# A change to a kernel

A Trainium2 kernel in raw Bass. Each change is traced through the code before it is run; then its result is given, and at the end why.

## The inputs

From the reference program:

~~~python
kernel_name = 'mk_decoder_preln_d2_seqx_r8_a91ad9'
~~~

The reference program's inputs, by name, type and shape:

~~~text
x: float32 [4, 256, 256]
itok_BxS_13_99985: int32 [4, 256]
ctx_2048: float32 [4, 256, 256]
L0_attn_Wq: float32 [256, 256]
L0_attn_bq: float32 [256]
L0_attn_Wk: float32 [64, 256]
L0_attn_bk: float32 [64]
L0_attn_Wv: float32 [64, 256]
L0_attn_bv: float32 [64]
L0_attn_Wo: float32 [256, 256]
L0_attn_bo: float32 [256]
L0_ffn_gate_w: float32 [8, 256]
L0_ffn_w1: float32 [8, 256, 352]
L0_ffn_w2: float32 [8, 176, 256]
L0_ffn_sw1: float32 [176, 256]
L0_ffn_sw2: float32 [176, 256]
L0_ffn_sw3: float32 [256, 176]
L1_attn_in_proj_w: float32 [2112, 256]
L1_attn_conv1d_weight: float32 [1536, 1, 4]
L1_attn_conv1d_bias: float32 [1536]
L1_attn_z_bias: float32 [512]
L1_attn_D: float32 [64]
L1_attn_out_proj_w: float32 [256, 512]
L1_ffn_gate_weight: float32 [8, 256]
L1_ffn_gate_up_weights: float32 [8, 352, 256]
L1_ffn_down_weights: float32 [8, 256, 176]
L1_ffn_shared_gate_up: float32 [704, 256]
L1_ffn_shared_down: float32 [256, 352]
~~~

## The kernel

This version passes the check below. Parts that the changes do not touch are left out, as marked.

~~~python
from contextlib import ExitStack
import numpy as np
import concourse.bass as bass
from concourse import mybir
ALU = mybir.AluOpType
ACT = mybir.ActivationFunctionType
AX = mybir.AxisListType
F32 = mybir.dt.float32
BF16 = mybir.dt.bfloat16
I32 = mybir.dt.int32
U32 = mybir.dt.uint32
P = 128
B, L, D = 4, 256, 256
TOK = B * L
NT = L // P
KD = D // P
EPS = 1e-5
NH, HD = 16, 16
NKV = 4
QSCALE = HD ** -0.5
NEG = -1e30
SLOTS = 6
KQ = SLOTS * HD
VW = 32
VOCAB, E0 = 12500, 4
PER_EXPERT = VOCAB // E0
NE, FE = 8, 176
HALF = TOK // 2
TH = HALF // P
ROUTED = NE * FE // P
SHARED = {"C": 2, "F": 3}
WCOLS = KD * 2 * P + D
DI, NS, NG, NV = 512, 64, 8, 64
PV = DI // NV
CONV = DI + 2 * NG * NS
CT = CONV // P
KS = 4
NB = 12
HG = 4
NHG = NV // HG
RR = 3 + 3 * HG
RA = HG // 2 * 3 * NHG
def schedule(stages):
    steps = []
    after = {s: stages[i + 1] if i + 1 < len(stages) else None for i, s in enumerate(stages)}
    def norm(s, b):
        if after[s] is not None:
            steps.append(("ln", after[s], b))
    def turn(s, b):
        if s is not None and s != "E":
            steps.append(("lt", s, b))
# ... lines 52 to 55 left out
    for s in stages:
        steps.append(("switch", s, 0))
        nxt = after[s]
# ... lines 59 to 110 left out
        elif s in "CF":
# ... lines 112 to 125 left out
        elif s == "D":
            def prep(u):
                return [("dz", s, u), ("dt", s, u), ("acum", s, u), ("at", s, u), ("xt", s, u)]
            for i in range(CT // 2):
                steps.append(("din", s, (0, i)))
            steps.extend(prep(0))
            steps.append(("cb", s, 0))
            while late:
                turn(*late.pop(0))
            for u in range(B * NT):
                b, c = divmod(u, NT)
                ahead = []
                if b + 1 < B:
                    ahead += [("din", s, (b + 1, 3 * c + i)) for i in range(3)]
                if u + 1 < B * NT:
                    ahead += prep(u + 1)
                cut = -(-len(ahead) // 4)
                for q in range(4):
                    steps.append(("ssd", s, (u, q)))
                    steps.extend(ahead[q * cut:(q + 1) * cut])
                if u + 1 < B * NT:
                    steps.append(("cb", s, u + 1))
                steps.append(("state", s, u))
                steps.append(("dy", s, u))
                if c == NT - 1:
                    norm(s, b)
                    if b:
                        turn(nxt, b - 1)
            late.append((nxt, B - 1))
    return steps
def number(steps):
    at = {r: {} for r in "TVAOGWY"}
    def fill(ring, *key):
        at[ring][key] = len(at[ring])
    for kind, s, i in steps:
        if kind in ("lt", "m_t", "gate", "cw_t", "acum", "at", "dy"):
# ... lines 162 to 191 left out
        if kind in ("b_y", "moe_y"):
# ... lines 193 to 203 left out
        if kind == "ssd":
            for k in range(4):
                fill("A", kind, s, i[0], 4 * i[1] + k)
# ... lines 207 to 216 left out
def decoder(nc, A, out, stages="ABCDEF"):
    steps = schedule(stages)
    at = number(steps)
    with ExitStack() as ctx:
        def sb(name, shape, dt=F32):
            return ctx.enter_context(nc.sbuf_tensor("s_" + name, shape, dt))
        def ps(name):
            return ctx.enter_context(nc.psum_tensor(name, [P, 512], F32))
        def sem(name):
            return ctx.enter_context(nc.semaphore(name))
        bank = [ps(f"bank{i}") for i in range(8)]
        V = bank[0:2]
        AR = [bank[2], bank[3], bank[6]]
        O = bank[4:6]
        T = bank[7]
        G = bank[0:4]
        CW = bank[4]
        Y = bank[5:7]
# ... lines 235 to 242 left out
        ident = sb("ident", [P, P])
        identb = sb("identb", [P, P], BF16)
        masks = sb("masks", [P, 2 * P], BF16)
        maskt = sb("maskt", [P, P], BF16)
        ctxn = sb("ctxn", [P, B * NT, D])
        wqkv = sb("wqkv", [P, KD, 384])
        wo = sb("wo", [P, KD, D])
# ... lines 250 to 252 left out
        ctxT = sb("ctxT", [P, E0, KD, D])
        mask = sb("mask", [P, E0, TOK], BF16)
        NW = 3
        wmoe = sb("wmoe", [P, NW, WCOLS])
# ... lines 257 to 274 left out
        ARENA = 23600
        arena = sb("arena", [P, ARENA])
        at_ = [0]
        def cut(words, dt=F32, parts=P):
            a = arena[0:parts, at_[0]:at_[0] + words]
            at_[0] += words
            assert at_[0] <= ARENA, at_
            return a if dt is F32 else a.bitcast(dt)
        QT = cut(2 * NH * L // 2, BF16).rearrange("p (c h q) -> p c h q", c=2, h=NH)
        KT = cut(2 * NH * L // 2, BF16).rearrange("p (c h q) -> p c h q", c=2, h=NH)
# ... lines 285 to 290 left out
        MT = cut(L // 2, BF16, 2 * NH)
        NPT = 4
        PT = cut(NPT * 512).rearrange("p (c n) -> p c n", c=NPT)
# ... lines 294 to 301 left out
        NA = 3
# ... lines 303 to 307 left out
        NRAW = 2
# ... lines 309 to 311 left out
        zs = cut(2 * DI).rearrange("p (c n) -> p c n", c=2)
# ... lines 313 to 316 left out
        AT = cut(2 * P // 2, BF16, RA).rearrange("p (i s) -> p i s", i=2)
        nAT = cut(2 * P // 2, BF16, RA).rearrange("p (i s) -> p i s", i=2)
        rows_s = cut(NHG * HG * P // 2, BF16, RR).rearrange("p (j g s) -> p j g s", j=HG, g=NHG)
        rows_z = cut(NHG * P // 2, BF16, RR).rearrange("p (g z) -> p g z", g=NHG)
        Xt = cut(2 * DI).rearrange("p (c n) -> p c n", c=2)
        Bt = cut(DI)
        XD = cut(DI)
        Du = cut(2 * DI).rearrange("p (c n) -> p c n", c=2)
        CBs = cut(NG * P).rearrange("p (g s) -> p g s", g=NG)
        NM = 3
        M = cut(NM * 512).rearrange("p (c n) -> p c n", c=NM)
        stt = cut(NG // 2 * NS).rearrange("p (g n) -> p g n", g=NG // 2)
        yo = cut(DI)
        yf = cut(DI)
        yfT = cut(DI).rearrange("p (k q) -> p k q", k=DI // P)
        def sems(names):
            return [sem(n) for n in names.split()]
        x_in, const_in, attn_in, ctx_in, tok_in, gate_in, mix_in, hot_in = sems(
            "x_in const_in attn_in ctx_in tok_in gate_in mix_in hot_in")
# ... lines 336 to 338 left out
        t_full, t_read, v_full, v_read, a_full, a_read, o_read = sems(
            "t_full t_read v_full v_read a_full a_read o_read")
# ... lines 341 to 351 left out
        ap_ready, decin_ready, dec_ready, rows_landed = sems("ap_ready decin_ready dec_ready rows_landed")
        du_ready, xd_ready, m_ready, m_used, yf_ready = sems("du_ready xd_ready m_ready m_used yf_ready")
# ... lines 354 to 356 left out
        def ln_index(s, b):
            return first[s] * B + b
        def attn_index(s, b):
            return attns.index(s) * B + b
        def xn_of(s, b):
            if s == "E":
                k = sum(t < s for t in turned) % 2
                return xnT[:, k].rearrange("p k t -> p (k t)").rearrange("p (n d) -> p n d", d=D)[:, NT * b:NT * b + NT, :]
            return xn[:, ln_index(s, b) % 2]
        def xnT_of(s):
            return xnT[:, turned.index(s) % 2]
        def added(s, b):
            if s in "AE":
                return attn_added, attn_index(s, b) + 1
            if s in "BCF":
                return y_read, at["Y"][s, b] + 1
            return v_read, at["V"]["dy", s, NT * b + 1] + 1
        def previous(s):
            return added(stages[first[s] - 1], B - 1)
        def on_pool(pair):
            return False
        def ssd_on_pool(hg):
            return hg % 4 == 3
# ... lines 380 to 382 left out
        def row(name, n):
            return A[name].rearrange("(a n) -> a n", a=1).to_broadcast([P, n])
        block = ctx.enter_context(nc.Block())
        m_pool = sem("m_pool")
        def g_other(s):
            return sum(k[0] == "b_h" for k in at["G"])
        def conv(eng, e, s, i, ready):
            b, j = i
            n = b * (CT // 2) + j
            r = raw[:, n % NRAW]
            eng.wait_ge(a_read, at["A"]["din", s, b, j] + 1)
            if b >= 2:
                eng.wait_ge(v_read, at["V"]["dy", s, NT * (b - 2) + 1] + 1)
# ... lines 396 to 408 left out
        def conv_index(i):
            b, j = i
            mine = [on_pool(q) == on_pool(j) for q in range(CT // 2)]
            return b * sum(mine) + sum(mine[:j])
        def decayed(eng, e, s, i, mine):
            u, q = i
            for hg in range(4 * q, 4 * q + 4):
                if ssd_on_pool(hg) != mine:
                    continue
                k = NHG * u + hg
                if hg < 4:
                    eng.wait_ge(v_read, at["V"]["cb", s, u, 1] + 1)
                eng.wait_ge(a_read, at["A"]["ssd", s, u, hg] + 1)
                m = M[:, k % NM, :].rearrange("p (h z) -> p h z", h=HG)
                e.tensor_tensor(m, m, CBs[:, hg // (NV // NG):NG:NG // HG, :],
                                ALU.mult).then_inc(m_sem(hg), 1)
        def m_sem(hg):
            return m_pool if ssd_on_pool(hg) else m_ready
        def m_value(u, hg):
            mine = [ssd_on_pool(q) == ssd_on_pool(hg) for q in range(NHG)]
            return u * sum(mine) + sum(mine[:hg + 1])
        def silu(act, a, s, m):
            b, j = divmod(m, CT // 2)
            act.wait_ge(conv_pool if on_pool(j) else conv_dve, KS * (conv_index((b, j)) + 1))
            v = xs[:, b % 2, 2 * j:2 * j + 2, :]
            a.activation(v, v, ACT.Silu).then_inc(xs_ready, 1)
        def moe_half(s, hf):
            return 2 * (s == "F" and "C" in first) + hf
        def stage_of(ring, key):
            return key[0] if ring == "Y" else key[1]
        def w_all(s):
            return 2 * (SHARED[s] + ROUTED)
        def stack_end(k, t):
            s = attns[k // B]
            return at["A"]["stack_t", s, k % B, t, 2 if s == "A" else 3]
        @block.sync
        def _(sp):
# ... lines 446 to 464 left out
            for kind, s, i in steps:
# ... lines 466 to 477 left out
                elif kind == "switch" and s == "D":
                    if first[s]:
                        sp.wait_ge(*previous(s))
                    sp.dma_start(rows_s[3:RR, :, :, :], A["onehot"]).then_inc(hot_in, 16)
                    sp.dma_start(rows_z[0:3, :, :], A["ones3"]).then_inc(hot_in, 16)
                elif kind == "moe" and i[1] < SHARED[s] + ROUTED:
                    k = at["G"]["moe", s, i[0], i[1]] - g_other(s)
                    if k >= NW:
                        sp.wait_ge(w_used, k - NW + 1)
                    sp.dma_start(wmoe[:, k % NW, :], A["w" + s][i[1]]).then_inc(w_in[k % NW], 16)
                elif kind == "at":
                    sp.wait_ge(t_read, at["T"]["at", s, i] + 1)
                    if i:
                        sp.wait_ge(a_full, at["A"]["ssd", s, i - 1, NHG - 1] + 1)
                    for j in range(HG):
                        h = 3 * NHG * (j % 2)
                        sp.dma_start(rows_s[0:3, j, :, :], AT[h:h + 3 * NHG, j // 2, :]).then_inc(rows_landed, 16)
                    for h in range(2):
                        sp.dma_start(rows_z[3 + 6 * h:9 + 6 * h, :, :], nAT[:, h, :]).then_inc(rows_landed, 16)
# ... lines 497 to 503 left out
        def _(pool):
            g = nc.gpsimd
            own = [0]
            def link(ins):
                own[0] += 1
                ins.then_inc(pl, 1)
                pool.wait_ge(pl, own[0])
            link(g.memset(mhalf[:, :], -0.5))
            for kind, s, i in steps:
# ... lines 513 to 553 left out
                elif kind == "switch" and s == "D":
                    if first[s]:
                        pool.wait_ge(*previous(s))
                    g.memset(raw[:, :, :, 0:KS - 1], 0.0).then_inc(raw_cleared, 1)
                    pool.wait_ge(raw_cleared, 1)
                elif kind == "din" and on_pool(i[1]):
                    conv(pool, g, s, i, conv_pool)
# ... lines 561 to 573 left out
                elif kind == "xt":
# ... lines 575 to 577 left out
                    if i >= 2:
                        pool.wait_ge(yf_ready, i - 1)
                    g.tensor_tensor(Du[:, c, :].rearrange("p (h w) -> p h w", w=PV),
                                    Xt[:, c, :].rearrange("p (h w) -> p h w", w=PV),
                                    dtb[:, c, 7, :].unsqueeze(2).to_broadcast([P, NV, PV]), ALU.mult).then_inc(du_ready, 1)
                    if c == 0:
                        pool.wait_ge(dec_ready, i + 1)
# ... lines 585 to 592 left out
        def _(act):
            a = nc.scalar
            own = [0]
            def link(ins):
                own[0] += 1
                ins.then_inc(ac, 1)
                act.wait_ge(ac, own[0])
            def start(s):
                if first[s]:
                    act.wait_ge(*previous(s))
            for kind, s, i in steps:
# ... lines 604 to 628 left out
                elif kind == "pv":
# ... lines 630 to 633 left out
                    if p >= NPT:
                        kk, jj = divmod(p - NPT, NB)
                        act.wait_ge(pv_used, 8 * kk + 1 + (jj if jj < 4 else 4 + (jj - 4) // 2))
                    a.activation(PT[:, p % NPT, :], AR[n % 3][:, :], ACT.Exp).then_inc(a_read, 1)
                elif kind == "y_t":
                    b, q = i
# ... lines 640 to 687 left out
                elif kind == "dz":
                    if i % NT == 0:
                        silu(act, a, s, i // NT * (CT // 2) + CT // 2 - 1)
                    act.wait_ge(t_full, at["T"]["dz", s, i] + 1)
                    if i >= 2:
                        act.wait_ge(du_ready, i - 1)
                    a.copy(dtb[:, i % 2, 0, :], T[:, 0:NV]).then_inc(t_read, 1)
                    act.wait_ge(v_read, at["V"]["dz", s, i] + 1)
                    if i >= 2:
# ... lines 697 to 718 left out
                elif kind == "xt":
                    n = at["A"]["xt", s, i, 0]
                    act.wait_ge(a_full, n + 1)
                    if i >= 2:
                        act.wait_ge(m_used, NHG * (i - 1))
                        act.wait_ge(du_ready, i - 1)
                    a.copy(Xt[:, i % 2, :], AR[n % 3][:, :]).then_inc(a_read, 1)
                    if i % 2 == 0:
                        n = at["A"]["xt", s, i, 1]
                        act.wait_ge(a_full, n + 1)
                        if i:
                            act.wait_ge(t_full, at["T"]["state", s, i - 2] + 1)
                        a.copy(Bt, AR[n % 3][:, :]).then_inc(a_read, 1)
                elif kind == "ssd":
                    u, q = i
                    for hg in range(4 * q, 4 * q + 4):
                        n = at["A"]["ssd", s, u, hg]
                        k = NHG * u + hg
                        act.wait_ge(a_full, n + 1)
                        if k >= NM:
                            act.wait_ge(m_used, k - NM + 1)
                        a.activation(M[:, k % NM, :], AR[n % 3][:, :], ACT.Exp).then_inc(a_read, 1)
                elif kind == "state" and i % 2 == 0:
                    act.wait_ge(t_full, at["T"]["state", s, i] + 1)
                    if i:
                        act.wait_ge(v_full, at["V"]["state", s, i - 1, 1] + 1)
                    a.copy(stt[:, :, :], T[:, 0:NG // 2 * NS].rearrange("p (g n) -> p g n", g=NG // 2)).then_inc(t_read, 1)
                elif kind == "dy":
                    act.wait_ge(t_full, at["T"]["dy", s, i] + 1)
                    if i:
                        act.wait_ge(v_full, at["V"]["dy", s, i - 1] + 1)
                    a.copy(yfT[:, :, :], T[:, :].rearrange("p (k q) -> p k q", k=DI // P)).then_inc(t_read, 1)
        @block.tensor
        def _(pe):
            mm = nc.tensor.matmul
            tr = nc.tensor.transpose
            def t_bank(*key):
                if at["T"][key]:
                    pe.wait_ge(t_read, at["T"][key])
                return T
            def v_bank(*key):
                n = at["V"][key]
                if n >= 2:
                    pe.wait_ge(v_read, n - 1)
                return V[n % 2]
            def a_bank(*key):
                n = at["A"][key]
                if n >= 3:
                    pe.wait_ge(a_read, n - 2)
                return AR[n % 3]
            def o_bank(*key):
                n = at["O"][key]
                if n >= 2:
                    pe.wait_ge(o_read, n - 1)
                return O[n % 2]
            def scan(s, u, hg):
                pe.wait_ge(m_sem(hg), m_value(u, hg))
                k = NHG * u + hg
                bk = O[at["O"]["ssd", s, u] % 2]
                for h in range(HG):
                    head = NHG * h + hg
                    ins = mm(bk[:, head * PV:(head + 1) * PV], M[:, k % NM, h * P:(h + 1) * P],
                             Xt[:, u % 2, head * PV:(head + 1) * PV], start=True, stop=True)
                ins.then_inc(m_used, 1)
            pe.wait_ge(const_in, 64)
            for kind, s, i in steps:
                if kind == "switch":
# ... lines 786 to 799 left out
                    if s == "D":
                        pe.wait_ge(mix_in, 96)
                        pe.wait_ge(hot_in, 32)
# ... lines 803 to 884 left out
                    def values(j):
                        q, h4 = (0, j) if j < 4 else (1, j - 4)
                        kept = [12 * ka + j] if q == 0 else [12 * ka + 4 + 2 * h4, 12 * ka + 5 + 2 * h4]
                        bk = O[at["O"]["pv", s, i, q] % 2]
                        if h4 == 0:
                            o_bank("pv", s, i, q)
                        pe.wait_ge(a_read, at["A"]["pv", s, i, j if q == 0 else 5 + 2 * h4] + 1)
                        for kt in range(q + 1):
                            for h in range(4 * h4, 4 * h4 + 4):
                                g = h // (NH // NKV) if s == "A" else h
                                c32 = slice(VW * (h % 4), VW * (h % 4) + VW)
                                ins = mm(bk[c32, h4 * P:(h4 + 1) * P], vaug[:, ka % 3, kt, g, :],
                                         PT[:, kept[kt] % NPT, (h % 4) * P:(h % 4 + 1) * P],
                                         start=(kt == 0), stop=(kt == q), skip_group_check=True)
                        ins.then_inc(pv_used, 1)
# ... lines 900 to 906 left out
                elif kind == "y_t":
# ... lines 908 to 1046 left out
                elif kind == "cb":
                    b, c = divmod(i, NT)
                    for par in range(2):
                        bk = v_bank("cb", s, i, par)
                        rows = slice(NS * par, NS * par + NS)
                        for g2_ in range(NG // 2):
                            ins = mm(bk[:, g2_ * P:(g2_ + 1) * P], xs[rows, b % 2, 4 + g2_, c * P:(c + 1) * P],
                                     xs[rows, b % 2, 8 + g2_, c * P:(c + 1) * P], start=True, stop=True)
                        ins.then_inc(v_full, 1)
                elif kind == "ssd":
                    u, q = i
                    if q == 0:
                        pe.wait_ge(rows_landed, 16 * 6 * (u + 1))
                        o_bank("ssd", s, u)
                        pe.wait_ge(a_read, at["A"]["xt", s, u, 0] + 1)
                    for hg in range(4 * q, 4 * q + 4):
                        bk = a_bank("ssd", s, u, hg)
                        mm(bk[:, :], identb[:, :], maskt[:, :].unsqueeze(1).to_broadcast([P, HG, P]),
                           start=True, stop=False, skip_group_check=True)
                        mm(bk[:, :], rows_z[:, hg, :], rows_s[:, :, hg, :], start=False, stop=True,
                           skip_group_check=True).then_inc(a_full, 1)
                        if hg:
                            scan(s, u, hg - 1)
                    if q == 3:
                        scan(s, u, NHG - 1)
# ... lines 1072 to 1080 left out
                elif kind == "state":
                    b = i // NT
                    pe.wait_ge(t_read, at["T"]["state", s, i - 1] + 1)
                    for par in range(2):
                        bk = v_bank("state", s, i, par)
                        rows = slice(NS * par, NS * par + NS)
                        for g2_ in range(NG // 2):
                            ins = mm(bk[:, g2_ * NS:(g2_ + 1) * NS], xs[rows, b % 2, 8 + g2_, P:L], stt[rows, g2_, :],
                                     start=True, stop=True)
                        ins.then_inc(v_full, 1)
                elif kind == "dy":
                    bk = t_bank("dy", s, i)
                    pe.wait_ge(yf_ready, i + 1)
                    for k in range(DI // P):
                        ins = tr(bk[:, k * P:(k + 1) * P], yf[:, k * P:(k + 1) * P], ident[:, :])
                    ins.then_inc(t_full, 1)
                    bk = v_bank("dy", s, i)
                    pe.wait_ge(t_read, at["T"]["dy", s, i] + 1)
# ... lines 1099 to 1102 left out
        def _(dve):
            v = nc.vector
            own = [0]
            def link(ins):
                own[0] += 1
                ins.then_inc(dv, 1)
                dve.wait_ge(dv, own[0])
            dve.wait_ge(x_in, 64)
            for kind, s, i in steps:
# ... lines 1112 to 1181 left out
                elif kind == "y_t":
# ... lines 1183 to 1331 left out
                elif kind == "cb":
                    if i:
                        dve.wait_ge(m_pool, m_value(i - 1, NHG - 1))
                    for par in range(2):
                        n = at["V"]["cb", s, i, par]
                        dve.wait_ge(v_full, n + 1)
                        v.tensor_copy(CBs[:, par:NG:2, :], V[n % 2][:, :].rearrange("p (g s) -> p g s", g=NG // 2)
                                      ).then_inc(v_read, 1)
                elif kind == "ssd":
                    decayed(dve, v, s, i, False)
                elif kind == "state" and i % 2 == 1:
                    dve.wait_ge(dec_ready, i + 1)
                    for par in range(2):
# ... lines 1345 to 1348 left out
                        for g_ in range(NG // 2):
                            ins = v.tensor_tensor(o4[:, g_], V[n % 2][:, g_ * NS:(g_ + 1) * NS].rearrange("p (h w) -> p h w", w=PV),
                                                  e4[:, g_].unsqueeze(2).to_broadcast([P, NG, PV]), ALU.mult)
                        ins.then_inc(v_read, 1)
                elif kind == "dy":
                    b, c = divmod(i, NT)
                    n = at["O"]["ssd", s, i]
                    dve.wait_ge(m_used, NHG * (i + 1))
                    dve.wait_ge(du_ready, i + 1)
                    dve.wait_ge(zs_ready, i + 1)
                    if i:
                        dve.wait_ge(t_full, at["T"]["dy", s, i - 1] + 1)
                    v.tensor_tensor(yf, O[n % 2][:, :], Du[:, c, :], ALU.add).then_inc(o_read, 1)
                    dve.wait_ge(o_read, n + 1)
                    if c:
                        dve.wait_ge(v_read, at["V"]["state", s, i, 1] + 1)
                        link(v.tensor_tensor(yf, yf, yo, ALU.add))
                    v.tensor_tensor(yf, yf, zs[:, c, :], ALU.mult).then_inc(yf_ready, 1)
                    n = at["V"]["dy", s, i]
                    dve.wait_ge(v_full, n + 1)
                    v.tensor_tensor(x[:, i, :], x[:, i, :], V[n % 2][:, 0:D], ALU.add).then_inc(v_read, 1)
def layouts(inp):
    bf = np.dtype("bfloat16")
    f = {k: np.asarray(v) for k, v in inp.items()}
    def rows(w):
        return np.ascontiguousarray(w.reshape(-1, P, w.shape[1]).transpose(1, 0, 2))
# ... lines 1375 to 1388 left out
    def tiles(gate, up, down, n):
        pad = n * P - gate.shape[1]
        gate, up = (np.pad(w, ((0, 0), (0, pad))).reshape(KD, P, n, P) for w in (gate, up))
        down = np.pad(down, ((0, pad), (0, 0))).reshape(n, P, D)
        gu = np.stack([gate, up], 3).transpose(2, 1, 0, 3, 4).reshape(n, P, 2 * KD * P)
        return np.concatenate([gu, down], 2)
    def cat(w):
        return w.transpose(1, 0, 2).reshape(D, NE * FE)
# ... lines 1397 to 1414 left out
    turn = np.tile(np.cos(theta) + np.sin(theta), (1, 2)).astype(np.float32)
    arrays["rope"] = np.ascontiguousarray(np.concatenate([np.tile(turn * np.float32(QSCALE), (1, NH)), np.tile(turn, (1, NKV))],
                                                         1).reshape(NT, P, -1).transpose(1, 0, 2))
    expert = (np.arange(ROUTED * P) // FE).reshape(ROUTED, P)
    arrays["sel"] = np.tile(expert[None] == np.arange(NE)[:, None, None], (3, 1, 1)).astype(bf)
    arrays["iota"] = np.tile(np.arange(NE, dtype=np.float32), (P, 1))
    arrays["tri"] = np.stack([-(i[:, None] <= i[None, :]).astype(np.float32), -np.ones((P, P), np.float32)], 1)
    arrays["onehot"] = np.tile(np.repeat(np.eye(HG), 3, 0)[:, :, None, None], (1, 1, NHG, P)).astype(bf)
    arrays["ones3"] = np.ones((3, NHG, P)).astype(bf)
    return arrays
def kernel(**inputs):
    import concourse.bacc as bacc
    from concourse.bass_utils import run_bass_kernel_spmd
    nc = bacc.Bacc("TRN2", target_bir_lowering=False, num_devices=1)
    arrays = layouts(inputs)
    args = {n: nc.dram_tensor(f"in_{n}", a.shape, mybir.dt.from_np(a.dtype), kind="ExternalInput").ap()
            for n, a in arrays.items()}
    out = nc.dram_tensor("out_x", (B, L, D), F32, kind="ExternalOutput").ap()
    decoder(nc, args, out)
    r = run_bass_kernel_spmd(nc, [{f"in_{n}": a for n, a in arrays.items()}], core_ids=[0])
    return r.results[0]["out_x"]
~~~

## The check

Each version is built for the chip and then run in the instruction-level simulator with its race detector on. The run must end, and the outputs must be finite and agree with the reference within bounds. A version can fail by a data race, a semaphore race, a deadlock, NaN or inf, wrong values, a read of memory that it has not written, or a refusal by the build. The simulator fills memory that was never written with NaN and refuses most reads of bytes that still belong to an earlier tile. The race detector takes semaphore waits and drains, with what follows from them, as order. Queue order serves between TensorE's matmuls and transposes, except in the row-tile case below; on another engine it does not order a compute instruction's write after an earlier compute instruction's read, whatever the distance. It also counts as data races, when nothing orders them, two engines on one PSUM bank and 32-partition quadrant, reads included; two matmuls from different row tiles of one tiling mode into one bank and quadrant; and two Pool instructions in which different Q7 cores both read or both write the same 16 partitions, the cores being counted from each operand's start partition. A wait on an engine's compute instruction covers its earlier compute instructions. Most reads of SBUF or PSUM bytes last written under another tensor's name are refused, padding included.

## Change 1, to the kernel above

~~~diff
--- before.py
+++ after.py
@@ -29,6 +29,7 @@
 TH = HALF // P
 ROUTED = NE * FE // P
 SHARED = {"C": 2, "F": 3}
+EARLY = KD * (384 + D) + E0 * KD * D + E0 * TOK // 2
 WCOLS = KD * 2 * P + D
 DI, NS, NG, NV = 512, 64, 8, 64
 PV = DI // NV
@@ -38,6 +39,7 @@
 NB = 12
 HG = 4
 NHG = NV // HG
+LAG = 2
 RR = 3 + 3 * HG
 RA = HG // 2 * 3 * NHG
 def schedule(stages):
@@ -124,33 +126,43 @@
                     norm(s, b)
                     late.append((nxt, b))
         elif s == "D":
-            def prep(u):
-                return [("dz", s, u), ("dt", s, u), ("acum", s, u), ("at", s, u), ("xt", s, u)]
+            steps.append(("dz", s, 0))
             for i in range(CT // 2):
                 steps.append(("din", s, (0, i)))
-            steps.extend(prep(0))
-            steps.append(("cb", s, 0))
+                if i < 3:
+                    steps.append((("dt", "acum", "at")[i], s, 0))
             while late:
                 turn(*late.pop(0))
-            for u in range(B * NT):
+            steps.append(("zs", s, 0))
+            steps.append(("xt", s, 0))
+            steps.append(("cb", s, 0))
+            units = B * NT
+            for u in range(units + 1):
                 b, c = divmod(u, NT)
-                ahead = []
-                if b + 1 < B:
-                    ahead += [("din", s, (b + 1, 3 * c + i)) for i in range(3)]
-                if u + 1 < B * NT:
-                    ahead += prep(u + 1)
-                cut = -(-len(ahead) // 4)
-                for q in range(4):
-                    steps.append(("ssd", s, (u, q)))
-                    steps.extend(ahead[q * cut:(q + 1) * cut])
-                if u + 1 < B * NT:
-                    steps.append(("cb", s, u + 1))
-                steps.append(("state", s, u))
-                steps.append(("dy", s, u))
-                if c == NT - 1:
-                    norm(s, b)
-                    if b:
-                        turn(nxt, b - 1)
+                beside = {}
+                if u:
+                    beside[LAG] = [("y_t", s, u - 1)]
+                    beside[LAG + 1] = [("dy_t", s, u - 1)]
+                    beside[LAG + 3] = [("dy", s, u - 1)]
+                if u < units:
+                    beside.setdefault(1, []).append(("state", s, u))
+                if u < units and b + 1 < B:
+                    for i in range(3):
+                        beside.setdefault(4 * i + 1, []).append(("din", s, (b + 1, 3 * c + i)))
+                if u + 1 < units:
+                    for hg, kind in ((4, "dz"), (5, "dt"), (8, "acum"), (10, "at"), (11, "zs"), (13, "xt"), (14, "cb")):
+                        beside.setdefault(hg, []).append((kind, s, u + 1))
+                for hg in range(NHG if u < units else LAG + 4):
+                    if u < units:
+                        steps.append(("ssd", s, (u, hg)))
+                    elif hg == 0:
+                        steps.append(("ssd_end", s, units))
+                    steps.extend(beside.get(hg, []))
+                if c == 0 and b:
+                    norm(s, b - 1)
+                    if b > 1:
+                        turn(nxt, b - 2)
+            turn(nxt, B - 2)
             late.append((nxt, B - 1))
     return steps
 def number(steps):
@@ -158,7 +170,7 @@
     def fill(ring, *key):
         at[ring][key] = len(at[ring])
     for kind, s, i in steps:
-        if kind in ("lt", "m_t", "gate", "cw_t", "acum", "at", "dy"):
+        if kind in ("lt", "m_t", "gate", "cw_t", "acum", "at", "dy_t"):
             fill("T", kind, s, i)
         if kind == "dz":
             fill("V", kind, s, i)
@@ -202,8 +214,7 @@
             for par in range(2):
                 fill("V", kind, s, i, par)
         if kind == "ssd":
-            for k in range(4):
-                fill("A", kind, s, i[0], 4 * i[1] + k)
+            fill("A", kind, s, *i)
             if i[1] == 0:
                 fill("O", kind, s, i[0])
         if kind == "state" and i % 2 == 0:
@@ -245,13 +256,14 @@
         masks = sb("masks", [P, 2 * P], BF16)
         maskt = sb("maskt", [P, P], BF16)
         ctxn = sb("ctxn", [P, B * NT, D])
-        wqkv = sb("wqkv", [P, KD, 384])
-        wo = sb("wo", [P, KD, D])
+        early = sb("early", [P, EARLY])
+        wqkv = early[:, 0:KD * 384].rearrange("p (k n) -> p k n", k=KD)
+        wo = early[:, KD * 384:KD * (384 + D)].rearrange("p (k n) -> p k n", k=KD)
         bqkv = sb("bqkv", [P, 384])
         bo = sb("bo", [P, D])
         rope = sb("rope", [P, NT, 320])
-        ctxT = sb("ctxT", [P, E0, KD, D])
-        mask = sb("mask", [P, E0, TOK], BF16)
+        ctxT = early[:, KD * (384 + D):KD * (384 + D) + E0 * KD * D].rearrange("p (e k d) -> p e k d", e=E0, k=KD)
+        mask = early[:, EARLY - E0 * TOK // 2:].bitcast(BF16).rearrange("p (e t) -> p e t", e=E0)
         NW = 3
         wmoe = sb("wmoe", [P, NW, WCOLS])
         gatew = sb("gatew", [P, 2, KD, NE])
@@ -272,7 +284,7 @@
         zb = sb("zb", [P, DI])
         dskip = sb("dskip", [P, NV])
         tri = sb("tri", [P, 2, P])
-        ARENA = 23600
+        ARENA = 27200
         arena = sb("arena", [P, ARENA])
         at_ = [0]
         def cut(words, dt=F32, parts=P):
@@ -316,14 +328,21 @@
         ap_ = cut(3 * NV // 2, BF16).rearrange("p (j m g) -> p j m g", j=HG, m=3)
         AT = cut(2 * P // 2, BF16, RA).rearrange("p (i s) -> p i s", i=2)
         nAT = cut(2 * P // 2, BF16, RA).rearrange("p (i s) -> p i s", i=2)
-        rows_s = cut(NHG * HG * P // 2, BF16, RR).rearrange("p (j g s) -> p j g s", j=HG, g=NHG)
-        rows_z = cut(NHG * P // 2, BF16, RR).rearrange("p (g z) -> p g z", g=NHG)
+        RS, RZ = NHG * HG * P // 2, NHG * P // 2
+        rows_s = [a.rearrange("p (j g s) -> p j g s", j=HG, g=NHG)
+                  for a in (cut(RS, BF16, RR), early[0:RR, 0:RS].bitcast(BF16))]
+        rows_z = [a.rearrange("p (g z) -> p g z", g=NHG)
+                  for a in (cut(RZ, BF16, RR), early[0:RR, RS:RS + RZ].bitcast(BF16))]
+        XS = NHG * P
+        xsp = [a.rearrange("p (g h j q w) -> p g h j q w", g=HG, h=NHG // HG, j=HG, w=PV)
+               for a in (cut(XS), wmoe[:, :, :].rearrange("p n w -> p (n w)")[:, 0:XS])]
+        ys = cut(DI)
         Xt = cut(2 * DI).rearrange("p (c n) -> p c n", c=2)
         Bt = cut(DI)
         XD = cut(DI)
         Du = cut(2 * DI).rearrange("p (c n) -> p c n", c=2)
-        CBs = cut(NG * P).rearrange("p (g s) -> p g s", g=NG)
-        NM = 3
+        CBs = cut(2 * NG * P).rearrange("p (c g s) -> p c g s", c=2, g=NG)
+        NM = 4
         M = cut(NM * 512).rearrange("p (c n) -> p c n", c=NM)
         stt = cut(NG // 2 * NS).rearrange("p (g n) -> p g n", g=NG // 2)
         yo = cut(DI)
@@ -350,6 +369,7 @@
         zs_ready, nab_ready, u_ready, w_ready, ln_ready, dt_ready = sems(
             "zs_ready nab_ready u_ready w_ready ln_ready dt_ready")
         ap_ready, decin_ready, dec_ready, rows_landed = sems("ap_ready decin_ready dec_ready rows_landed")
+        xsp_ready = sem("xsp_ready")
         du_ready, xd_ready, m_ready, m_used, yf_ready = sems("du_ready xd_ready m_ready m_used yf_ready")
         first = {s: i for i, s in enumerate(stages)}
         turned = [s for s in stages if s != "E"]
@@ -392,7 +412,7 @@
             r = raw[:, n % NRAW]
             eng.wait_ge(a_read, at["A"]["din", s, b, j] + 1)
             if b >= 2:
-                eng.wait_ge(v_read, at["V"]["dy", s, NT * (b - 2) + 1] + 1)
+                eng.wait_ge(v_read, at["V"]["state", s, NT * (b - 2) + 1, 1] + 1)
             for k in range(KS):
                 for h in range(2):
                     ct = 2 * j + h
@@ -411,17 +431,16 @@
             mine = [on_pool(q) == on_pool(j) for q in range(CT // 2)]
             return b * sum(mine) + sum(mine[:j])
         def decayed(eng, e, s, i, mine):
-            u, q = i
-            for hg in range(4 * q, 4 * q + 4):
-                if ssd_on_pool(hg) != mine:
-                    continue
-                k = NHG * u + hg
-                if hg < 4:
-                    eng.wait_ge(v_read, at["V"]["cb", s, u, 1] + 1)
-                eng.wait_ge(a_read, at["A"]["ssd", s, u, hg] + 1)
-                m = M[:, k % NM, :].rearrange("p (h z) -> p h z", h=HG)
-                e.tensor_tensor(m, m, CBs[:, hg // (NV // NG):NG:NG // HG, :],
-                                ALU.mult).then_inc(m_sem(hg), 1)
+            u, hg = i
+            if ssd_on_pool(hg) != mine:
+                return
+            k = NHG * u + hg
+            if hg < 4:
+                eng.wait_ge(v_read, at["V"]["cb", s, u, 1] + 1)
+            eng.wait_ge(a_read, at["A"]["ssd", s, u, hg] + 1)
+            m = M[:, k % NM, :].rearrange("p (h z) -> p h z", h=HG)
+            e.tensor_tensor(m, m, CBs[:, u % 2, hg // (NV // NG):NG:NG // HG, :],
+                            ALU.mult).then_inc(m_sem(hg), 1)
         def m_sem(hg):
             return m_pool if ssd_on_pool(hg) else m_ready
         def m_value(u, hg):
@@ -478,8 +497,11 @@
                 elif kind == "switch" and s == "D":
                     if first[s]:
                         sp.wait_ge(*previous(s))
-                    sp.dma_start(rows_s[3:RR, :, :, :], A["onehot"]).then_inc(hot_in, 16)
-                    sp.dma_start(rows_z[0:3, :, :], A["ones3"]).then_inc(hot_in, 16)
+                    sp.wait_ge(attn_in, 80)
+                    sp.wait_ge(ctx_in, 32)
+                    for c in range(2):
+                        sp.dma_start(rows_s[c][3:RR, :, :, :], A["onehot"]).then_inc(hot_in, 16)
+                        sp.dma_start(rows_z[c][0:3, :, :], A["ones3"]).then_inc(hot_in, 16)
                 elif kind == "moe" and i[1] < SHARED[s] + ROUTED:
                     k = at["G"]["moe", s, i[0], i[1]] - g_other(s)
                     if k >= NW:
@@ -487,13 +509,13 @@
                     sp.dma_start(wmoe[:, k % NW, :], A["w" + s][i[1]]).then_inc(w_in[k % NW], 16)
                 elif kind == "at":
                     sp.wait_ge(t_read, at["T"]["at", s, i] + 1)
-                    if i:
-                        sp.wait_ge(a_full, at["A"]["ssd", s, i - 1, NHG - 1] + 1)
+                    if i >= 2:
+                        sp.wait_ge(a_full, at["A"]["ssd", s, i - 2, NHG - 1] + 1)
                     for j in range(HG):
                         h = 3 * NHG * (j % 2)
-                        sp.dma_start(rows_s[0:3, j, :, :], AT[h:h + 3 * NHG, j // 2, :]).then_inc(rows_landed, 16)
+                        sp.dma_start(rows_s[i % 2][0:3, j, :, :], AT[h:h + 3 * NHG, j // 2, :]).then_inc(rows_landed, 16)
                     for h in range(2):
-                        sp.dma_start(rows_z[3 + 6 * h:9 + 6 * h, :, :], nAT[:, h, :]).then_inc(rows_landed, 16)
+                        sp.dma_start(rows_z[i % 2][3 + 6 * h:9 + 6 * h, :, :], nAT[:, h, :]).then_inc(rows_landed, 16)
             for landed, loads in ((x_in, 4), (const_in, 4), (attn_in, 5), (ctx_in, 2), (gate_in, 3), (mix_in, 6)):
                 sp.wait_ge(landed, 16 * loads)
             for b in range(B):
@@ -554,6 +576,8 @@
                 elif kind == "switch" and s == "D":
                     if first[s]:
                         pool.wait_ge(*previous(s))
+                    for a in xsp:
+                        g.memset(a, 0.0)
                     g.memset(raw[:, :, :, 0:KS - 1], 0.0).then_inc(raw_cleared, 1)
                     pool.wait_ge(raw_cleared, 1)
                 elif kind == "din" and on_pool(i[1]):
@@ -577,6 +601,12 @@
                     pool.wait_ge(dt_ready, i + 1)
                     if i >= 2:
                         pool.wait_ge(yf_ready, i - 1)
+                    if i >= 2:
+                        pool.wait_ge(m_used, NHG * (i - 1))
+                    x5 = Xt[:, c, :].rearrange("p (j g q w) -> p g j q w", j=HG, g=HG, w=PV)
+                    for h in range(HG):
+                        ins = g.tensor_copy(xsp[c][:, :, h, :, h, :], x5[:, :, :, h, :])
+                    ins.then_inc(xsp_ready, 1)
                     g.tensor_tensor(Du[:, c, :].rearrange("p (h w) -> p h w", w=PV),
                                     Xt[:, c, :].rearrange("p (h w) -> p h w", w=PV),
                                     dtb[:, c, 7, :].unsqueeze(2).to_broadcast([P, NV, PV]), ALU.mult).then_inc(du_ready, 1)
@@ -635,7 +665,7 @@
                         kk, jj = divmod(p - NPT, NB)
                         act.wait_ge(pv_used, 8 * kk + 1 + (jj if jj < 4 else 4 + (jj - 4) // 2))
                     a.activation(PT[:, p % NPT, :], AR[n % 3][:, :], ACT.Exp).then_inc(a_read, 1)
-                elif kind == "y_t":
+                elif kind == "y_t" and s != "D":
                     b, q = i
                     act.wait_ge(pv_used, 8 * attn_index(s, b) + 4 * (q + 1))
                     if (b, q) > (0, 0):
@@ -686,12 +716,13 @@
                     if j:
                         silu(act, a, s, m - 1)
                 elif kind == "dz":
-                    if i % NT == 0:
-                        silu(act, a, s, i // NT * (CT // 2) + CT // 2 - 1)
                     act.wait_ge(t_full, at["T"]["dz", s, i] + 1)
                     if i >= 2:
                         act.wait_ge(du_ready, i - 1)
                     a.copy(dtb[:, i % 2, 0, :], T[:, 0:NV]).then_inc(t_read, 1)
+                elif kind == "zs":
+                    if i % NT == 0:
+                        silu(act, a, s, i // NT * (CT // 2) + CT // 2 - 1)
                     act.wait_ge(v_read, at["V"]["dz", s, i] + 1)
                     if i >= 2:
                         act.wait_ge(yf_ready, i - 1)
@@ -720,8 +751,9 @@
                     n = at["A"]["xt", s, i, 0]
                     act.wait_ge(a_full, n + 1)
                     if i >= 2:
-                        act.wait_ge(m_used, NHG * (i - 1))
+                        act.wait_ge(xsp_ready, i - 1)
                         act.wait_ge(du_ready, i - 1)
+                        act.wait_ge(xd_ready, (i - 2) // 2 + 1)
                     a.copy(Xt[:, i % 2, :], AR[n % 3][:, :]).then_inc(a_read, 1)
                     if i % 2 == 0:
                         n = at["A"]["xt", s, i, 1]
@@ -730,21 +762,25 @@
                             act.wait_ge(t_full, at["T"]["state", s, i - 2] + 1)
                         a.copy(Bt, AR[n % 3][:, :]).then_inc(a_read, 1)
                 elif kind == "ssd":
-                    u, q = i
-                    for hg in range(4 * q, 4 * q + 4):
-                        n = at["A"]["ssd", s, u, hg]
-                        k = NHG * u + hg
-                        act.wait_ge(a_full, n + 1)
-                        if k >= NM:
-                            act.wait_ge(m_used, k - NM + 1)
-                        a.activation(M[:, k % NM, :], AR[n % 3][:, :], ACT.Exp).then_inc(a_read, 1)
+                    u, hg = i
+                    n = at["A"]["ssd", s, u, hg]
+                    k = NHG * u + hg
+                    act.wait_ge(a_full, n + 1)
+                    if k >= NM:
+                        act.wait_ge(m_used, k - NM + 1)
+                    a.activation(M[:, k % NM, :], AR[n % 3][:, :], ACT.Exp).then_inc(a_read, 1)
                 elif kind == "state" and i % 2 == 0:
                     act.wait_ge(t_full, at["T"]["state", s, i] + 1)
                     if i:
                         act.wait_ge(v_full, at["V"]["state", s, i - 1, 1] + 1)
                     a.copy(stt[:, :, :], T[:, 0:NG // 2 * NS].rearrange("p (g n) -> p g n", g=NG // 2)).then_inc(t_read, 1)
-                elif kind == "dy":
-                    act.wait_ge(t_full, at["T"]["dy", s, i] + 1)
+                elif kind == "y_t" and s == "D":
+                    act.wait_ge(m_used, NHG * (i + 1))
+                    if i:
+                        act.wait_ge(v_full, at["V"]["y_t", s, i - 1] + 1)
+                    a.copy(ys, O[at["O"]["ssd", s, i] % 2][:, :]).then_inc(o_read, 1)
+                elif kind == "dy_t":
+                    act.wait_ge(t_full, at["T"]["dy_t", s, i] + 1)
                     if i:
                         act.wait_ge(v_full, at["V"]["dy", s, i - 1] + 1)
                     a.copy(yfT[:, :, :], T[:, :].rearrange("p (k q) -> p k q", k=DI // P)).then_inc(t_read, 1)
@@ -772,13 +808,17 @@
                     pe.wait_ge(o_read, n - 1)
                 return O[n % 2]
             def scan(s, u, hg):
+                k = NHG * u + hg
+                if hg == 0:
+                    bk = o_bank("ssd", s, u)
+                    pe.wait_ge(xsp_ready, u + 1)
                 pe.wait_ge(m_sem(hg), m_value(u, hg))
-                k = NHG * u + hg
                 bk = O[at["O"]["ssd", s, u] % 2]
-                for h in range(HG):
-                    head = NHG * h + hg
-                    ins = mm(bk[:, head * PV:(head + 1) * PV], M[:, k % NM, h * P:(h + 1) * P],
-                             Xt[:, u % 2, head * PV:(head + 1) * PV], start=True, stop=True)
+                quarter, h = divmod(hg, HG)
+                for j in range(HG):
+                    ins = mm(bk[j * 32:(j + 1) * 32, quarter * P:(quarter + 1) * P],
+                             xsp[u % 2][:, quarter, h, j, :, :].rearrange("p q w -> p (q w)"),
+                             M[:, k % NM, j * P:(j + 1) * P], start=(h == 0), stop=(h == HG - 1), skip_group_check=True)
                 ins.then_inc(m_used, 1)
             pe.wait_ge(const_in, 64)
             for kind, s, i in steps:
@@ -799,7 +839,7 @@
                         pe.wait_ge(gate_in, 48)
                     if s == "D":
                         pe.wait_ge(mix_in, 96)
-                        pe.wait_ge(hot_in, 32)
+                        pe.wait_ge(hot_in, 64)
                 elif kind == "lt":
                     n = ln_index(s, i)
                     bk = t_bank("lt", s, i)
@@ -904,6 +944,12 @@
                         values(4 + (step - 7) // 2)
                     if step == NB - 1:
                         values(7)
+                elif kind == "y_t" and s == "D":
+                    bk = v_bank("y_t", s, i)
+                    pe.wait_ge(o_read, at["O"]["ssd", s, i] + 1)
+                    for q in range(HG):
+                        ins = tr(bk[:, q * P:(q + 1) * P], ys[:, q * P:(q + 1) * P], ident[:, :])
+                    ins.then_inc(v_full, 1)
                 elif kind == "y_t":
                     b, q = i
                     bk = v_bank("y_t", s, i)
@@ -1054,21 +1100,20 @@
                                      xs[rows, b % 2, 8 + g2_, c * P:(c + 1) * P], start=True, stop=True)
                         ins.then_inc(v_full, 1)
                 elif kind == "ssd":
-                    u, q = i
-                    if q == 0:
+                    u, hg = i
+                    if hg == 0:
                         pe.wait_ge(rows_landed, 16 * 6 * (u + 1))
-                        o_bank("ssd", s, u)
-                        pe.wait_ge(a_read, at["A"]["xt", s, u, 0] + 1)
-                    for hg in range(4 * q, 4 * q + 4):
-                        bk = a_bank("ssd", s, u, hg)
-                        mm(bk[:, :], identb[:, :], maskt[:, :].unsqueeze(1).to_broadcast([P, HG, P]),
-                           start=True, stop=False, skip_group_check=True)
-                        mm(bk[:, :], rows_z[:, hg, :], rows_s[:, :, hg, :], start=False, stop=True,
-                           skip_group_check=True).then_inc(a_full, 1)
-                        if hg:
-                            scan(s, u, hg - 1)
-                    if q == 3:
-                        scan(s, u, NHG - 1)
+                    bk = a_bank("ssd", s, u, hg)
+                    mm(bk[:, :], identb[:, :], maskt[:, :].unsqueeze(1).to_broadcast([P, HG, P]),
+                       start=True, stop=False, skip_group_check=True)
+                    mm(bk[:, :], rows_z[u % 2][:, hg, :], rows_s[u % 2][:, :, hg, :], start=False, stop=True,
+                       skip_group_check=True).then_inc(a_full, 1)
+                    k = NHG * u + hg - LAG
+                    if k >= 0:
+                        scan(s, *divmod(k, NHG))
+                elif kind == "ssd_end":
+                    for k in range(NHG * i - LAG, NHG * i):
+                        scan(s, *divmod(k, NHG))
                 elif kind == "state" and i % 2 == 0:
                     bk = t_bank("state", s, i)
                     pe.wait_ge(xd_ready, i // 2 + 1)
@@ -1088,14 +1133,15 @@
                             ins = mm(bk[:, g2_ * NS:(g2_ + 1) * NS], xs[rows, b % 2, 8 + g2_, P:L], stt[rows, g2_, :],
                                      start=True, stop=True)
                         ins.then_inc(v_full, 1)
-                elif kind == "dy":
-                    bk = t_bank("dy", s, i)
+                elif kind == "dy_t":
+                    bk = t_bank("dy_t", s, i)
                     pe.wait_ge(yf_ready, i + 1)
                     for k in range(DI // P):
                         ins = tr(bk[:, k * P:(k + 1) * P], yf[:, k * P:(k + 1) * P], ident[:, :])
                     ins.then_inc(t_full, 1)
+                elif kind == "dy":
                     bk = v_bank("dy", s, i)
-                    pe.wait_ge(t_read, at["T"]["dy", s, i] + 1)
+                    pe.wait_ge(t_read, at["T"]["dy_t", s, i] + 1)
                     for k in range(DI // P):
                         ins = mm(bk[:, 0:D], yfT[:, k, :], wout[:, k, :], start=(k == 0), stop=(k == DI // P - 1))
                     ins.then_inc(v_full, 1)
@@ -1179,7 +1225,7 @@
                         dve.wait_ge(t_full, at["T"]["m_t", attns[(k - 1) // B], (k - 1) % B] + 1)
                     link(v.tensor_copy(mp[:, :, 0, :], nM))
                     v.tensor_tensor(mp[:, :, 1, :], nM, mp[:, :, 0, :], ALU.subtract).then_inc(mp_ready, 1)
-                elif kind == "y_t":
+                elif kind == "y_t" and s != "D":
                     b, q = i
                     k = attn_index(s, b)
                     n = at["V"]["y_t", s, i]
@@ -1330,12 +1376,12 @@
                     link(v.tensor_copy(ap_[:, :, 1, :], rest))
                     v.tensor_tensor(ap_[:, :, 2, :], rest, ap_[:, :, 1, :], ALU.subtract).then_inc(ap_ready, 1)
                 elif kind == "cb":
-                    if i:
-                        dve.wait_ge(m_pool, m_value(i - 1, NHG - 1))
+                    if i >= 2:
+                        dve.wait_ge(m_pool, m_value(i - 2, NHG - 1))
                     for par in range(2):
                         n = at["V"]["cb", s, i, par]
                         dve.wait_ge(v_full, n + 1)
-                        v.tensor_copy(CBs[:, par:NG:2, :], V[n % 2][:, :].rearrange("p (g s) -> p g s", g=NG // 2)
+                        v.tensor_copy(CBs[:, i % 2, par:NG:2, :], V[n % 2][:, :].rearrange("p (g s) -> p g s", g=NG // 2)
                                       ).then_inc(v_read, 1)
                 elif kind == "ssd":
                     decayed(dve, v, s, i, False)
@@ -1350,20 +1396,24 @@
                             ins = v.tensor_tensor(o4[:, g_], V[n % 2][:, g_ * NS:(g_ + 1) * NS].rearrange("p (h w) -> p h w", w=PV),
                                                   e4[:, g_].unsqueeze(2).to_broadcast([P, NG, PV]), ALU.mult)
                         ins.then_inc(v_read, 1)
-                elif kind == "dy":
+                elif kind == "y_t":
                     b, c = divmod(i, NT)
-                    n = at["O"]["ssd", s, i]
-                    dve.wait_ge(m_used, NHG * (i + 1))
+                    n = at["V"]["y_t", s, i]
+                    dve.wait_ge(v_full, n + 1)
                     dve.wait_ge(du_ready, i + 1)
                     dve.wait_ge(zs_ready, i + 1)
                     if i:
-                        dve.wait_ge(t_full, at["T"]["dy", s, i - 1] + 1)
-                    v.tensor_tensor(yf, O[n % 2][:, :], Du[:, c, :], ALU.add).then_inc(o_read, 1)
-                    dve.wait_ge(o_read, n + 1)
+                        dve.wait_ge(t_full, at["T"]["dy_t", s, i - 1] + 1)
+                    def quarters(a):
+                        return a.rearrange("p (j g f) -> p g j f", j=HG, g=HG)
+                    v.tensor_tensor(quarters(yf), V[n % 2][:, :].rearrange("p (g j f) -> p g j f", g=HG, j=HG),
+                                    quarters(Du[:, c, :]), ALU.add).then_inc(v_read, 1)
+                    dve.wait_ge(v_read, n + 1)
                     if c:
                         dve.wait_ge(v_read, at["V"]["state", s, i, 1] + 1)
                         link(v.tensor_tensor(yf, yf, yo, ALU.add))
                     v.tensor_tensor(yf, yf, zs[:, c, :], ALU.mult).then_inc(yf_ready, 1)
+                elif kind == "dy":
                     n = at["V"]["dy", s, i]
                     dve.wait_ge(v_full, n + 1)
                     v.tensor_tensor(x[:, i, :], x[:, i, :], V[n % 2][:, 0:D], ALU.add).then_inc(v_read, 1)
~~~

### Trace

1. The hunks in order.
 - `EARLY` and `LAG = 2` are new.
 - `schedule` for D goes per hg, with `zs`, `y_t`, `dy_t`, `ssd_end`. `number` puts `dy_t` in T and one A entry per `ssd`.
 - `wqkv`, `wo`, `ctxT`, `mask` become views of `early`. ARENA goes to 27200.
 - `rows_s`/`rows_z` are doubled (second copy in `early`). `xsp` is doubled (second copy in `wmoe`). `ys` is new, `CBs` doubled, NM is 4. `xsp_ready` is added.
 - `conv` waits on `state`. `decayed` takes one hg. SP sends four constant loads, and `at` waits on unit i-2.
 - Pool clears and fills `xsp`. ACT splits `dz`/`zs`, changes the `xt` waits and copies O to `ys`.
 - PE `scan` accumulates transposed output, then `y_t` transposes it. DVE adds from V and indexes `CBs` by u%2.

2. Sizes. RS = 16·4·128/2 = 4096, RZ = 1024, together 5120 words. EARLY = 1280 + 2048 + 2048 = 5376, so both fit. XS = 2048 against `wmoe` 3·768 = 2304, so it fits. The arena's new cuts are 2048 + 512 + 1024 + 512 = 4096 words against 3600 of growth. Some cuts are left out, so neither the arena sum nor the SBUF total can be formed.

3. Does the new product give the same numbers? Old head = 16j + hg. With hg = 4·quarter + h, `x5` splits heads as 16j + 4g + q, and the copy fills `xsp[c][:, :, h, :, h, :]` from q = h. A stationary slice is 32 columns (q w), nonzero only at q = h. Output partition is 32j + 8q + w and column is quarter·128 + z. Four steps h = 0..3 add disjoint q rows. The transpose of quarter g puts (j q w) in the columns. DVE reads `(g j f)` and writes `(j g f)`, which is column 128j + 32g + f = 8·(16j + 4g + q) + w. This matches `Du`, `zs` and `yo`.

4. Can `start=(h == 0)` destroy another group? The Trainium skill's PSUM page says a first matmul clears bits over the whole bank in its quadrants, while data stays. Quarter 0 is closed at hg 3 before quarter 1 starts at hg 4, and j picks quadrant j. No open group loses its bits. Interleaved A matmuls go to other banks. The scan matmuls all use 128 rows, so there are no differing row tiles among them, and output starts 0/32/64/96 are legal.

5. Zeros in `xsp`: the Pool memsets precede the `raw` memset that increments `raw_cleared`, and Pool waits for it. That wait covers both clears. `wmoe` was last read by C's matmuls, and Pool first waits `previous(s)`, C's last `y_read`. The memset operand is a six-dimensional but contiguous view; whether the builder folds it cannot be read here. The copies have four dimensions, partition included, and are SBUF only.

6. Reuse of `xsp`: unit 2 waits `m_used` ≥ 16, unit 7 waits ≥ 96 (units 0 to 5 done). Slot u%2 is free. PE waits `xsp_ready` ≥ u+1 at scan hg 0. `Xt` is overwritten at i = 2 after `xsp_ready` 1, `du_ready` 1, `xd_ready` 1, and at i = 4 after 3, 3, 2. Those cover all its readers, as PE no longer reads `Xt`.

7. M ring: exp k waits `m_used` ≥ k-3, hence scan k-4. PE at k fills A(k), then scans k-2. For k = 4 the exp needs scan 0, which PE ran at step 2. At u = 8, `ssd_end` scans k = 126 and 127, and `y_t` 7 follows at hg 2, `dy_t` at 3, `dy` at 5; `range(LAG + 4)` reaches 5. There is no cycle.

8. O banks. Scan(u,0) at hg 2 waits for unit u-2's `o_read`. ACT copies unit u-1 after `m_used` ≥ 16u, reached by the scan inside step (u,1). PE writes the other O bank meanwhile. ACT does exp(u,2) before the copy, and of ACT PE needs only that copy for `y_t`, so neither blocks the other. `ys` is rewritten after `v_full` of the previous `y_t`.

9. DVE rewrites. `CBs[i % 2]` at i = 2 follows `m_pool` for unit 0. DVE's own reads of unit 0 are ordered because PE waited `m_ready` for them before filling cb 2, and DVE waits that `v_full`. If `zs` is written at `dz`, is it safe against the unit i-2 read? PE's `dy_t` (hg 3) waits `yf_ready` before its `dz` (hg 4), and the DVE and ACT waits on the fills carry that order. The same chain covers `dec`: DVE's state read precedes `yf`, and PE's state wait on `xd_ready` covers the XD read.

10. `conv` waits for `V["state", NT*(b-2)+1, 1]`. Units 1, 3, ... have that key. State is the last reader of `xs` for that batch; cb and xt transposes come earlier on PE. For b = 2 the first din is at u = 2, after state 1 at u = 1. This closes.

11. Rows. SP writes slot i%2 after `a_full` of unit i-2's last fill. At i = 2, unit 0 is complete. `rows_landed` 96(u+1) is exact: SP's next batch waits T `at` u+1, which PE issues at hg 10, after its own wait at hg 0. That also protects `AT`. `hot_in` reaches 4·16 = 64 and PE waits 64. `attn_in` 80 and `ctx_in` 32 match five and two loads. Bytes in `early` keep one tensor name.

12. Step order. `norm(s, b - 1)` comes after u = 2b, where `dy` of 2b-1 has passed. At u = 8, `turn(nxt, 2)` is followed by another `turn(nxt, B - 2)`. Is T filled twice? With nxt = E, `s != "E"` drops both. T order is state, dy_t, dz, acum, at, and each fill waits all previous reads.

13. Are the borrowed bytes needed later? No second load of `wqkv`, `wo` or `ctxT` is counted at the end, and E is not projected through `xnT` as A is. Whether E reads them lies in left-out lines. F's first three loads into `wmoe` wait only `w_used`, which C already satisfies. Whether SP reaches them before D's last odd scan depends on left-out SP lines for E. A wait there on an E fill by PE would order it, since PE follows all D scans.

14. Weighing. Index maps, slot waits and step order all close on printed lines. The riskiest new access is `xsp[1]` in `wmoe`. Its entry is closed by `pool.wait_ge(*previous(s))` and its reuse by `m_used`; its release to F rests on unseen SP lines. The space total and the memset view are lesser doubts. The forecast is that the version will pass.

Verdict before the run: it passes the check (chance of passing: 77 in 100).

### Result

The version passed the check.

## Why change 1 passed

A near version deadlocked:

~~~text
DeadlockException: Deadlock detected!
simulate(): machine quiescent with 34 timeline(s) still parked — deadlock:
  core 0 I-1110: parked on SemWait { wait: SyncWait { sync_type: semaphore, id: 152, ant_name: Some("conv_dve"), wait_mode: sem_ge_imm, wait_value: Some(24), wait_reg: None }, receive_overhead_ns: 8 }
  core 0 I-149: parked on SemWait { wait: SyncWait { sync_type: semaphore, id: 118, ant_name: Some("t_read"), wait_mode: sem_ge_imm, wait_value: Some(29), wait_reg: None }, receive_overhead_ns: 0 }
[cut]
~~~

From that version to this one:

~~~diff
--- before.py
+++ after.py
@@ -717,6 +717,4 @@
                         silu(act, a, s, m - 1)
                 elif kind == "dz":
-                    if i % NT == 0:
-                        silu(act, a, s, i // NT * (CT // 2) + CT // 2 - 1)
                     act.wait_ge(t_full, at["T"]["dz", s, i] + 1)
                     if i >= 2:
@@ -724,4 +722,6 @@
                     a.copy(dtb[:, i % 2, 0, :], T[:, 0:NV]).then_inc(t_read, 1)
                 elif kind == "zs":
+                    if i % NT == 0:
+                        silu(act, a, s, i // NT * (CT // 2) + CT // 2 - 1)
                     act.wait_ge(v_read, at["V"]["dz", s, i] + 1)
                     if i >= 2:
~~~

The easiest place to break was the ACT order at the start of D. The schedule now issues `("dz", s, 0)` before any `din`. CT is 12, so the batch's last `silu` is m = 5 and waits `conv_dve` ≥ 4·6 = 24. The message shows exactly this wait. DVE's conv of tile 5 first waits `a_read` for `("din", s, (0, 5))`, six `din` steps after `dz`.

In the near version that `silu` stood ahead of the `dtb` copy under `dz`. Its ACT stream therefore stopped before the `t_read` increment and before the later `din` work (those ACT lines are partly left out). The `t_read` ≥ 29 wait is likely SP's under `at`; the message names no engine.

In the passing version `dz` only copies T. The `silu` sits under `zs`, placed after all six `din` steps. For unit 2 the order also holds: `dz` comes at hg 4 of unit 1, the last `din` at hg 9, `zs` at 11, and then `xt` at 13 and `cb` at 14; `cb` reads that tile through `xs[rows, b % 2, 8 + g2_, ...]`.

The deciding rule comes from the code: an engine stream blocks at a wait, so what the wait needs must not depend on later steps of that stream.

On a chip. No chip run of this version is shown, and a pass in the simulator leaves that open.

The trace in hindsight. The forecast was right, but the place the near version broke was never tested: step 1 lists "ACT splits `dz`/`zs`" and no step follows `silu`'s `conv_dve` wait. Step 7's "There is no cycle" covers only the M ring and the tail, and its numbers recount. Steps 3, 4, 6, 8 and 11 close real risks with correct numbers. Step 9 reasons from "If `zs` is written at `dz`" instead of the printed `yf_ready` wait under `zs`. Steps 2, 5 and 13 leave the space total, the memset view and the release of `wmoe` to F open on left-out lines or builder behaviour; the pass settles all three for the check.

To carry over. When a change moves a step earlier in a schedule shared by several engines, check every wait inside that step's handler on each engine against the steps that now come later in the same stream, starting with the first unit.
